# A change to a kernel

A Trainium2 kernel in Tile for eight cores. Each change is traced through the code before it is run; then its result is given, and at the end why.

## The inputs

From the reference program:

~~~python
kernel_name = 'mk_audio_tower_d1_tok_audfeat1024_r4_a05583'
~~~

The reference program's inputs, by name, type and shape, before any split over the cores:

~~~text
x: bfloat16 [64, 125, 128]
L0_tok_W: bfloat16 [256, 256]
L0_tok_b: bfloat16 [256]
L0_tok_gamma: bfloat16 [256]
L0_tok_beta: bfloat16 [256]
L0_attn_Wq: bfloat16 [256, 256]
L0_attn_Wk: bfloat16 [256, 256]
L0_attn_Wv: bfloat16 [256, 256]
L0_attn_Wo: bfloat16 [256, 256]
L0_ffn_router_w: bfloat16 [256, 4]
L0_ffn_router_b: bfloat16 [4]
L0_ffn_w1: bfloat16 [4, 256, 1024]
L0_ffn_w3: bfloat16 [4, 256, 1024]
L0_ffn_w2: bfloat16 [4, 1024, 256]
~~~

## The kernel

This version passes the check below.

~~~python
from types import SimpleNamespace
from concourse import bass, mybir
from concourse.libnrt import (
    PhysicalAddress,
    get_dma_mask_from_physical,
    logical_to_physical_core_id,
)
F32 = mybir.dt.float32
BF16 = mybir.dt.bfloat16
U32 = mybir.dt.uint32
ACT = mybir.ActivationFunctionType
ALU = mybir.AluOpType
AX = mybir.AxisListType
NT = 4
def input_shard_spec():
    return {"x": (("core_a", "core_b", "hbm"), None, None)}
SEM = 0.13
RATX = 2.0
WALL = {"V": 0.06, "S": 0.06, "G": 0.06, "T": 0.02}
class Buf:
    def __init__(self, pool):
        self.pool, self.users, self.slot = pool, [], None
class Op:
    def __init__(self, name, alts, deps, bufs, tab, prio, ready):
        self.name, self.alts, self.deps, self.bufs = name, alts, deps, bufs
        self.tab, self.prio, self.ready, self.flex = tab, prio, ready, prio > 17
        self.start = self.end = self.eng = self.fn = None
class Plan:
    def __init__(self, pools):
        self.pools = pools
        self.ops, self.writers = [], {}
    def op(self, name, alts, r=(), w=(), b=(), tab=None, prio=0.0, ready=0.0):
        deps = set()
        for k in r:
            deps |= set(self.writers[k])
        o = Op(name, alts, deps, list(b), tab, prio, ready)
        for k in w:
            self.writers.setdefault(k, []).append(o)
        for x in b:
            x.users.append(o)
        self.ops.append(o)
        return o
    def run(self, switch_pen=2.0, load=1.283, bias={"V": 0.5, "S": 0.5, "G": 0.0}):
        free = {e: 0.0 for e in "VSGTX"}
        busy = {e: 0.0 for e in "VSGTX"}
        tabs = {None}
        slots = {p: [[] for _ in range(n)] for p, n in self.pools.items()}
        pend = list(self.ops)
        tab_sets = {"sqrt": {"sqrt"}, "ln": {"ln"}, "exp": {"exp", "tanh"}, "silu": {"silu", "tanh"},
                    "tanh": {"exp", "tanh"}}
        done = []
        while pend:
            best = None
            cands = []
            for o in pend:
                if any(d.end is None for d in o.deps):
                    continue
                slot_ready, pick = 0.0, {}
                ok = True
                for x in o.bufs:
                    if x.slot is None:
                        bs = None
                        for i, occ in enumerate(slots[x.pool]):
                            if any(i == v and k.pool == x.pool for k, v in pick.items()):
                                continue
                            if any(u.end is None for u in occ):
                                continue
                            f = max([u.end for u in occ], default=0.0) + SEM * bool(occ)
                            if bs is None or f < bs[0]:
                                bs = (f, i)
                        if bs is None:
                            ok = False
                            break
                        pick[x] = bs[1]
                        slot_ready = max(slot_ready, bs[0])
                if not ok:
                    continue
                alt = None
                for eng, cost, fn in o.alts:
                    rd = max(o.ready, slot_ready)
                    for d in o.deps:
                        rd = max(rd, d.end + (WALL[eng] if d.eng == eng else SEM))
                    sw = eng == "S" and o.tab is not None and o.tab not in tabs
                    st = max(free[eng], rd - (load if sw else 0))
                    c = cost + (load if sw else 0)
                    key = st + c + (bias.get(eng, 0.0) if o.flex else 0.0)
                    if alt is None or key < alt[6]:
                        alt = (st + c, st, eng, c, fn, sw, key)
                cands.append((alt, o, pick))
            if not cands:
                raise ValueError("stuck: " + " ".join(o.name for o in pend if all(d.end is not None for d in o.deps)))
            t0 = min(c[0][1] for c in cands)
            near = [c for c in cands if c[0][1] <= t0 + 0.03]
            eng0 = min(near, key=lambda c: c[0][1])[0][2]
            near = [c for c in near if c[0][2] == eng0]
            (fin, st, eng, cost, fn, sw, _), o, pick = min(
                near, key=lambda c: (c[1].prio + (switch_pen if c[0][5] else 0), c[0][1]))
            if sw:
                tabs = tab_sets[o.tab]
            for x, i in pick.items():
                x.slot = i
                slots[x.pool][i] = x.users
            o.start, o.end, o.eng, o.fn = fin - (cost - (load if sw else 0)), fin, eng, fn
            free[eng] = fin
            busy[eng] += cost
            pend.remove(o)
            done.append(o)
        done.sort(key=lambda o: o.start)
        self.busy = busy
        return done
def plan(K, groups=((0,), (1,), (2, 3)), period=10.0, ffn_off=50.0, unit=1.6, rush=0.0):
    P = Plan({"bk": 7, "y": 1, "sq": 2, "f4": 4, "b2": 12, "ap": 4, "silu": 8, "hT": 4, "kT": 2, "qT": 2,
              "gT": 2, "xn": 2, "xT": 2, "o": 2, "aug": 2})
    SQ2 = 2.0 ** 0.5
    ap = lambda x, *a, **k: K.view(x, *a, **k)
    vcost = lambda n, x=1.0: 0.07 + n / 0.96e3 / x
    scost = lambda n: 0.06 + n / 1.2e3
    gcost = lambda n: 0.19 + n * 1.75e-3
    mm = lambda n: n * 0.066 / 128
    def copies(n, dst, srcf, x=2.0, vonly=False):
        def v():
            K.V.tensor_copy(dst(), srcf())
        def s():
            K.S.activation(dst(), srcf(), ACT.Copy)
        return [("V", vcost(n, x), v)] + ([] if vonly else [("S", scost(n), s)])
    bx = [Buf("bk") for _ in range(2)]
    for h in range(2):
        def f(h=h):
            K.V.tensor_copy(K.xst[:, h].rearrange("p j (t f) -> p j t f", t=8), K.xv[:, h])
        P.op(f"xst{h}", [("V", 0.34, f)], w=[f"xst{h}"], ready=4.2, prio=-20)
        def f(h=h):
            p = ap(bx[h], BF16, 512).rearrange("p (j x) -> p j x", j=8)
            for j in range(8):
                K.T.transpose(p[:, j, :], K.xst[:, h, j, :], K.ident[0:64, 0:64])
        P.op(f"xtr{h}", [("T", 0.45, f)], r=[f"xst{h}"], w=[f"xtr{h}"], b=[bx[h]], prio=-20)
        dst = lambda h=h: K.pT[:, h].rearrange("p b i j -> p i b j")
        srcf = lambda h=h: ap(bx[h], BF16, 512).rearrange("p (j i b) -> p i b j", j=8, i=8)
        P.op(f"pT{h}", copies(512, dst, srcf, x=1.0), r=[f"xtr{h}"], w=["pT"], b=[bx[h]], prio=-20)
    for wi, nm in enumerate(("Wq", "Wk", "Wv", "Wo")):
        pb = Buf("bk")
        pr = (-19, -19, -18, 6)[wi]
        if nm == "Wo":
            for kd in range(2):
                def f(kd=kd):
                    for ko in range(2):
                        K.G.tensor_copy(
                            K.wost[:, kd, ko].rearrange("o (g ms d) -> o g ms d", g=2, ms=4),
                            K.wraw["Wo"][:, ko, :].rearrange("o (ms g d) -> o g ms d", ms=4, g=4)[:, 2 * kd:2 * kd + 2])
                P.op(f"wost{kd}", [("G", 0.5, f)], w=["wost"], ready=6.0, prio=pr)
        def f(nm=nm, pb=pb):
            p = ap(pb, BF16, 512).rearrange("p (k o) -> p k o", k=2)
            for kd in range(2):
                for ko in range(2):
                    src = K.wost[:, kd, ko] if nm == "Wo" else K.wraw[nm][:, ko, kd * 128:(kd + 1) * 128]
                    K.T.transpose(p[:, kd, ko * 128:(ko + 1) * 128], src, K.ident[:])
        P.op(f"wtr{nm}", [("T", 0.4, f)], r=["wost"] if nm == "Wo" else [], w=[f"wtr{nm}"], b=[pb], prio=pr,
             ready=(5.5, 6.0, 6.5, 7.0)[wi])
        P.op(f"wT{nm}", copies(512, lambda nm=nm: K.wT[nm][:].rearrange("p k o -> p (k o)"),
                               lambda pb=pb: ap(pb, BF16, 512)),
             r=[f"wtr{nm}"], w=[f"wT{nm}"], b=[pb], prio=pr)
    def rstd_ops(nm, t, eps, prio):
        def f():
            K.G.tensor_tensor(out=K.s[t][nm + "r"][:], in0=K.s[t][nm + "ve"][:], in1=K.mhalf[:], op=ALU.pow)
        P.op(f"{nm}r{t}", [("G", 0.55, f)], r=[f"{nm}st{t}"], w=[f"{nm}r{t}"], prio=prio)
    def stats_op(nm, t, src, eps, r, b, prio):
        def f():
            s = K.s[t]
            K.V.bn_stats(out=s[nm + "st"][:], in_=src())
            K.V.bn_aggr(out=s[nm + "mv"][:], in_=s[nm + "st"][:])
            K.V.tensor_scalar(out=s[nm + "ve"][:], in0=s[nm + "mv"][:, 1:2], scalar1=eps, scalar2=None, op0=ALU.add)
        P.op(f"{nm}st{t}", [("V", 0.72, f)], r=r, w=[f"{nm}st{t}"], b=b, prio=prio)
    def tr2_ops(nm, t, src, dst, r, w, b_src, b_dst, prio):
        pb = Buf("bk")
        def f():
            p = ap(pb, BF16, 256).rearrange("p (k x) -> p k x", k=2)
            for k in range(2):
                K.T.transpose(p[:, k, :], src()[:, k * 128:(k + 1) * 128], K.ident[:])
        P.op(f"{nm}tr{t}", [("T", 0.2, f)], r=r, w=[f"{nm}tr{t}"], b=[pb, *b_src], prio=prio)
        P.op(f"{nm}ev{t}", copies(256, lambda: dst(), lambda: ap(pb, BF16, 256)), r=[f"{nm}tr{t}"], w=w,
             b=[pb, *b_dst], prio=prio)
    Tk = {}
    for t in range(NT):
        g_of = next(g for g in groups if t in g)
        p0 = t * period
        bp = lambda x, p0=p0: p0 + x
        s = lambda t=t: K.s[t]
        py, xn, xT = Buf("bk"), Buf("xn"), Buf("xT")
        def f(t=t, py=py):
            p = ap(py, F32, 256)
            for h in range(2):
                K.T.matmul(p, K.pT[:, h, 2 * t:2 * t + 2], K.Wt[:, h, :], start=(h == 0), stop=False)
            K.T.matmul(p, K.onesr[:], K.vecs["tok_b"][0:1, :], start=False, stop=True)
        P.op(f"py{t}", [("T", 0.64, f)], r=["pT"], w=[f"py{t}"], b=[py], prio=bp(0))
        stats_op("l1", t, lambda py=py: ap(py, F32, 256), 1e-6, [f"py{t}"], [py], bp(0.5))
        rstd_ops("l1", t, 1e-6, bp(1))
        if t in (0, 1):
            def f(t=t, py=py):
                s = K.s[t]
                K.V.scalar_tensor_tensor(out=s["h1"][:], in0=ap(py, F32, 256), scalar=s["l1mv"][:, 0:1],
                                         in1=K.vecs["tok_gamma"][:], op0=ALU.subtract, op1=ALU.mult)
            P.op(f"h1a{t}", [("V", 0.4, f)], r=[f"l1st{t}"], w=[f"h1a{t}"], b=[py], prio=bp(1))
            def f(t=t):
                s = K.s[t]
                K.V.scalar_tensor_tensor(out=s["h1"][:], in0=s["h1"][:], scalar=s["l1r"][:],
                                         in1=K.vecs["tok_beta"][:], op0=ALU.mult, op1=ALU.add)
            P.op(f"h1{t}", [("V", 0.4, f)], r=[f"h1a{t}", f"l1r{t}"], w=[f"h1{t}"], prio=bp(2))
        else:
            def f(t=t, py=py):
                s = K.s[t]
                K.V.tensor_scalar(out=s["h1"][:], in0=ap(py, F32, 256), scalar1=s["l1mv"][:, 0:1],
                                  scalar2=s["l1r"][:], op0=ALU.subtract, op1=ALU.mult)
            P.op(f"h1a{t}", [("V", 0.4, f)], r=[f"l1st{t}", f"l1r{t}"], w=[f"h1a{t}"], b=[py], prio=bp(1))
            def f(t=t):
                s = K.s[t]
                K.G.tensor_tensor(out=s["h1"][:], in0=s["h1"][:], in1=K.vecs["tok_gamma"][:], op=ALU.mult)
                K.G.tensor_tensor(out=s["h1"][:], in0=s["h1"][:], in1=K.vecs["tok_beta"][:], op=ALU.add)
            P.op(f"h1{t}", [("G", 1.45, f)], r=[f"h1a{t}"], w=[f"h1{t}"], prio=bp(2))
        stats_op("l2", t, lambda t=t: K.s[t]["h1"][:], 1e-5, [f"h1{t}"], [], bp(3))
        rstd_ops("l2", t, 1e-5, bp(3.5))
        def f(E="V", t=t, xn=xn):
            s = K.s[t]
            getattr(K, E).tensor_scalar(out=ap(xn, BF16, 256), in0=s["h1"][:], scalar1=s["l2mv"][:, 0:1],
                              scalar2=s["l2r"][:], op0=ALU.subtract, op1=ALU.mult)
        P.op(f"xn{t}", [("V", 0.35, f)] + ([("G", 0.75, lambda f=f: f("G"))] if t else []), r=[f"l2r{t}", f"l2st{t}"], w=[f"xn{t}"], b=[xn], prio=bp(4))
        tr2_ops("xT", t, lambda xn=xn: ap(xn, BF16, 256), lambda xT=xT: ap(xT, BF16, 256),
                [f"xn{t}"], [f"xT{t}"], [xn], [xT], bp(4.5))
        pq, pv, aug, sq, qT, kT = Buf("bk"), Buf("bk"), Buf("aug"), Buf("sq"), Buf("qT"), Buf("kT")
        xTk = lambda xT=xT: ap(xT, BF16, 256).rearrange("p (k x) -> p k x", k=2)
        def f(pq=pq, xTk=xTk):
            p = ap(pq, F32, 512).rearrange("p (i x) -> p i x", i=2)
            for i, nm in enumerate(("Wq", "Wk")):
                for k in range(2):
                    K.T.matmul(p[:, i], xTk()[:, k, :], K.wT[nm][:, k, :], start=(k == 0), stop=(k == 1))
        P.op(f"pq{t}", [("T", 0.6 if t > 1 else 0.86, f)], r=[f"xT{t}", "wTWq", "wTWk"], w=[f"pq{t}"], b=[pq, xT], prio=bp(6))
        for i in range(2):
            def dst(i=i, aug=aug):
                return K.sl(aug, (K.AQ, K.AK)[i], [[32, 16], [1, 16]])
            def srcf(i=i, pq=pq):
                return ap(pq, F32, 512).rearrange("p (i h d) -> p i h d", i=2, h=16)[:, i]
            def fs(dst=dst, srcf=srcf, i=i):
                K.S.activation(dst(), srcf(), ACT.Copy, scale=(SQ2, -SQ2)[i])
            def fv(dst=dst, srcf=srcf, i=i):
                K.V.tensor_scalar(out=dst(), in0=srcf(), scalar1=(SQ2, -SQ2)[i], scalar2=None, op0=ALU.mult)
            P.op(f"qk{i}{t}", [("S", 0.27, fs), ("V", 0.34, fv)], r=[f"pq{t}"], w=[f"qk{t}"], b=[pq, aug], prio=bp(7))
        def f(pv=pv, xTk=xTk):
            p = ap(pv, F32, 256).rearrange("p (b x) -> p b x", b=2)
            for b in range(2):
                for k in range(2):
                    for s_ in range(2):
                        K.T.matmul(p[64 * s_:64 * s_ + 64, b], xTk()[:, k, b * 64:(b + 1) * 64], K.wv[:, k, s_],
                                   start=(k == 0), stop=(k == 1), tile_position=(0, 64 * s_))
        P.op(f"pv{t}", [("T", 0.55, f)], r=[f"xT{t}", "wTWv"], w=[f"pv{t}"], b=[pv, xT], prio=bp(12))
        for s_ in range(2):
            def f(t=t, pv=pv, s_=s_):
                src = ap(pv, F32, 256).rearrange("p (b g d) -> p b g d", b=2, g=8)
                K.S.activation(K.vblk[t][64 * s_:64 * s_ + 64, :, :, 17 * s_:17 * s_ + 16],
                               src[64 * s_:64 * s_ + 64], ACT.Copy)
            def f2(t=t, pv=pv, s_=s_):
                src = ap(pv, F32, 256).rearrange("p (b g d) -> p b g d", b=2, g=8)
                K.V.tensor_copy(K.vblk[t][64 * s_:64 * s_ + 64, :, :, 17 * s_:17 * s_ + 16],
                                src[64 * s_:64 * s_ + 64])
            P.op(f"v{s_}{t}", [("S", 0.27, f), ("V", 0.34, f2)], r=[f"pv{t}"], w=[f"v{t}"], b=[pv], prio=bp(13))
        def sqf(eng):
            def f(aug=aug, sq=sq):
                qk = K.sl(aug, K.AQ, [[542, 2], [32, 16], [1, 16]])
                (K.V if eng == "V" else K.G).tensor_tensor(
                    out=ap(sq, F32, 512).rearrange("p (i h d) -> p i h d", i=2, h=16), in0=qk, in1=qk, op=ALU.mult)
            return f
        P.op(f"sq{t}", [("V", 0.6, sqf("V"))] + ([("G", 1.15, sqf("G"))] if t else []), r=[f"qk{t}"], w=[f"sq{t}"],
             b=[aug, sq], prio=bp(7.5))
        def f(t=t, sq=sq, aug=aug):
            V, s = K.V, K.s[t]
            n, one_m, al = s["n"], s["one_m"], s["al"]
            V.tensor_reduce(out=n[:], in_=ap(sq, F32, 512).rearrange("p (i h d) -> p i h d", i=2, h=16),
                            axis=AX.X, op=ALU.add)
        P.op(f"n{t}", [("V", 0.6, f)], r=[f"sq{t}"], w=[f"n{t}"], b=[sq], prio=bp(8))
        def one(V, s, sl):
            V.tensor_scalar(out=s["one_m"][:], in0=s["n"][:], scalar1=-0.5, scalar2=1.0, op0=ALU.mult, op1=ALU.add)
        def nhl(V, s, sl):
            nhi = sl(K.AQ + 16, [[544, 2], [32, 16]])
            V.tensor_copy(nhi, s["n"][:])
            V.tensor_tensor(out=sl(K.AQ + 17, [[544, 2], [32, 16]]), in0=s["n"][:], in1=nhi, op=ALU.subtract)
        def flags(V, s, sl):
            for o_, op_ in ((23, ALU.is_ge), (24, ALU.is_le)):
                V.tensor_scalar(out=sl(K.AQ + o_, [[K.AR + (1 if o_ == 23 else -1), 2], [32, 16]]), in0=s["one_m"][:],
                                scalar1=0.0, scalar2=1e15, op0=op_, op1=ALU.mult)
        def rec(V, s, sl):
            V.reciprocal(s["al"][:], s["one_m"][:])
        def clip(V, s, sl):
            V.tensor_scalar(out=s["al"][:], in0=s["al"][:], scalar1=1e18, scalar2=-1e18, op0=ALU.min, op1=ALU.max)
        def ahl(V, s, sl):
            hi = sl(K.AQ + 20, [[K.AR, 2], [32, 16]])
            V.tensor_copy(hi, s["al"][:])
            V.tensor_copy(sl(K.AQ + 21, [[K.AR + 1, 2], [32, 16]]), hi)
            V.tensor_tensor(out=sl(K.AQ + 22, [[K.AR - 1, 2], [32, 16]]), in0=s["al"][:], in1=hi, op=ALU.subtract)
        def seq(*fs, t=t, aug=aug):
            def run(E="V"):
                for f_ in fs:
                    f_(getattr(K, E), K.s[t], lambda o_, d: K.sl(aug, o_, d))
            return run
        if t == 0:
            P.op(f"feat{t}", [("V", 1.4, seq(one, nhl, rec, flags, clip, ahl))], r=[f"n{t}", f"qk{t}", f"sq{t}"],
                 w=[f"feat{t}"], b=[aug], prio=bp(8.5))
        else:
            P.op(f"feat{t}", [("V", 0.5, seq(one, rec))], r=[f"n{t}"], w=[f"fA{t}"], prio=bp(8.4))
            f = seq(clip, ahl)
            P.op(f"fC{t}", [("V", 0.6, f), ("G", 1.0, lambda f=f: f("G"))], r=[f"fA{t}", f"qk{t}", f"sq{t}"],
                 w=[f"feat{t}"], b=[aug], prio=bp(8.5))
            f = seq(nhl, flags)
            P.op(f"fB{t}", [("V", 0.45, f), ("G", 1.0, lambda f=f: f("G"))], r=[f"fA{t}", f"qk{t}", f"sq{t}"],
                 w=[f"feat{t}"], b=[aug], prio=bp(8.5))
        for i in range(3):
            pb = Buf("bk")
            def f(i=i, pb=pb, aug=aug):
                p = ap(pb, BF16, 512).rearrange("p (m x) -> p m x", m=4)
                for m in range(4):
                    K.T.transpose(p[:, m, :], K.sl(aug, (K.AQ, K.AK, K.AR)[i] + 128 * m, [[1, 128]]), K.ident[:])
            P.op(f"aT{i}{t}", [("T", 0.35 if t > 1 else 0.43, f)], r=[f"feat{t}", f"qk{t}"], w=[f"aT{i}{t}"], b=[pb, aug], prio=bp(9.5))
            if i == 0:
                dst = lambda qT=qT: ap(qT, BF16, 512)
                srcf = lambda pb=pb: ap(pb, BF16, 512)
            else:
                dst = lambda kT=kT, i=i: ap(kT, BF16, 1024).rearrange(
                    "p (m b i j) -> p m b i j", m=4, b=2, i=2)[:, :, :, i - 1, :]
                srcf = lambda pb=pb: ap(pb, BF16, 512).rearrange("p (m b j) -> p m b j", m=4, b=2)
            P.op(f"aE{i}{t}", copies(512, dst, srcf), r=[f"aT{i}{t}"], w=[f"kq{t}"], b=[pb, qT if i == 0 else kT],
                 prio=bp(10))
        Tt, sT, sT1, gp, rat, wgt = Buf("f4"), Buf("b2"), Buf("b2"), Buf("b2"), Buf("b2"), Buf("b2")
        Tk[t] = Tt
        T3 = lambda Tt=Tt: ap(Tt, F32, 1024).rearrange("p (h j) -> p h j", h=16)
        b3 = lambda x: ap(x, BF16, 1024).rearrange("p (h j) -> p h j", h=16)
        for gp_ in range(2):
            pss = [Buf("bk") for _ in range(2)]
            def f(gp_=gp_, pss=pss, qT=qT, kT=kT):
                q_ = ap(qT, BF16, 512).rearrange("p (m x) -> p m x", m=4)
                k_ = ap(kT, BF16, 1024).rearrange("p (m b x) -> p m b x", m=4, b=2)
                for m in range(4):
                    for b in range(2):
                        for gi in range(2):
                            g = 2 * gp_ + gi
                            p = ap(pss[gi], F32, 512).rearrange("p (m x) -> p m x", m=4)
                            K.T.matmul(p[64 * b:64 * b + 64, m], q_[32 * g:32 * g + 32, m, 64 * b:64 * b + 64],
                                       k_[32 * g:32 * g + 32, m, b], start=True, stop=True,
                                       tile_position=(32 * g, 64 * b))
            P.op(f"S{gp_}{t}", [("T", 0.54, f)], r=[f"kq{t}"], w=[f"S{gp_}{t}"], b=[*pss, qT, kT],
                 prio=bp(11 + 0.3 * gp_))
            for gi in range(2):
                g, ps, Ap = 2 * gp_ + gi, pss[gi], Buf("ap")
                def f(ps=ps, Ap=Ap):
                    K.S.activation(ap(Ap, F32, 256).rearrange("p (m j) -> p m j", m=4),
                                   ap(ps, F32, 512).rearrange("p (m i j) -> p m i j", m=4, i=2)[:, :, 0, :], ACT.Relu)
                P.op(f"A{g}{t}", [("S", 0.27, f)], r=[f"S{gp_}{t}"], w=[f"A{g}{t}"], b=[ps, Ap],
                     prio=bp(11.2 + 0.3 * g))
                def f(g=g, ps=ps, Ap=Ap, T3=T3):
                    K.V.scalar_tensor_tensor(
                        out=T3()[:, 4 * g:4 * g + 4],
                        in0=ap(ps, F32, 512).rearrange("p (m i j) -> p m i j", m=4, i=2)[:, :, 1, :], scalar=1.0e6,
                        in1=ap(Ap, F32, 256).rearrange("p (m j) -> p m j", m=4), op0=ALU.min, op1=ALU.mult)
                P.op(f"T{g}{t}", [("V", 0.34, f)], r=[f"A{g}{t}"], w=[f"T{t}", f"T{g // 2}{t}h"], b=[ps, Ap, Tt],
                     prio=bp(11.4 + 0.3 * g))
        K.bufs[t] = dict(Tt=Tt, sT=sT, sT1=sT1, gp=gp, rat=rat, wgt=wgt)
    for gi, grp in enumerate(groups):
        pg = max(grp) * period
        parts = [(0, 16)] if min(grp) > 0 else [(0, 8), (8, 16)]
        for t in grp:
            B = K.bufs[t]
            for hf in range(2):
                sl_ = slice(512 * hf, 512 * hf + 512)
                for nm, bias in (("sT", 0.0), ("sT1", 1.0)):
                    def f(B=B, nm=nm, bias=bias, sl_=sl_):
                        K.S.activation(ap(B[nm], BF16, 1024)[:, sl_], ap(B["Tt"], F32, 1024)[:, sl_], ACT.Sqrt,
                                       bias=bias)
                    rr = [f"T{hf}{t}h"] + [f"T{o}" for o in grp if o < t] + [f"T0{o}h" for o in grp]
                    P.op(f"{nm}{hf}{t}", [("S", 0.53, f)], r=rr, w=[f"sq{nm}{t}", f"sqh{hf}{t}"], b=[B["Tt"], B[nm]],
                         tab="sqrt", prio=pg + 13 + 0.1 * (t - grp[0]))
            for h0, h1 in parts:
                q = f"{t}.{h0}"
                n_ = (h1 - h0) * 64
                rr = [f"sqsT{t}", f"sqsT1{t}"] if len(parts) == 1 else [f"sqh{h0 // 8}{t}"]
                def f(B=B, h0=h0, h1=h1):
                    b3 = lambda x: ap(x, BF16, 1024).rearrange("p (h j) -> p h j", h=16)[:, h0:h1]
                    K.V.tensor_tensor(out=b3(B["gp"]), in0=b3(B["sT"]), in1=b3(B["sT1"]), op=ALU.add)
                P.op(f"gp{q}", [("V", vcost(n_, 2), f)], r=rr, w=[f"gp{q}"], b=[B["sT"], B["sT1"], B["gp"]],
                     prio=pg + 14)
                def f(B=B, t=t, h0=h0, h1=h1):
                    V, s = K.V, K.s[t]
                    gp = ap(B["gp"], BF16, 1024).rearrange("p (h j) -> p h j", h=16)[:, h0:h1]
                    f1, f2 = K.f1[:, h0:h1], K.f2[:, h0:h1]
                    V.tensor_tensor(out=f1, in0=gp[:, :, 0:32], in1=gp[:, :, 32:64], op=ALU.min)
                    V.tensor_tensor(out=f2, in0=f1[:, :, 0:16], in1=f1[:, :, 16:32], op=ALU.min)
                    V.tensor_reduce(out=s["gm"][:, h0:h1], in_=f2, axis=AX.X, op=ALU.min)
                    with K.nc.allow_low_precision(reason="a row scale, which cancels in the normalisation"):
                        V.reciprocal(s["rg"][:, h0:h1], s["gm"][:, h0:h1])
                P.op(f"gm{q}", [("V", 0.5 + n_ * 0.00075, f)], r=[f"gp{q}"], w=[f"gm{q}"], b=[B["gp"]], prio=pg + 14.5)
                def f(E="V", B=B, t=t, h0=h0, h1=h1):
                    b3 = lambda x: ap(x, BF16, 1024).rearrange("p (h j) -> p h j", h=16)[:, h0:h1]
                    getattr(K, E).tensor_tensor(
                        out=b3(B["rat"]), in0=b3(B["gp"]),
                        in1=K.s[t]["rg"][:, h0:h1].unsqueeze(2).to_broadcast([128, h1 - h0, 64]), op=ALU.mult)
                P.op(f"rat{q}", [("V", vcost(n_, RATX), f)] + ([("G", 1.95, lambda f=f: f("G"))] if t else []),
                     r=[f"gm{q}"], w=[f"rat{q}"], b=[B["gp"], B["rat"]], prio=pg + 15)
        for t in grp:
            B = K.bufs[t]
            B["Ls"] = Buf("f4")
            for h0, h1 in parts:
                def f(B=B, h0=h0, h1=h1):
                    c = slice(64 * h0, 64 * h1)
                    K.S.activation(ap(B["Ls"], F32, 1024)[:, c], ap(B["rat"], BF16, 1024)[:, c], ACT.Ln)
                P.op(f"Ls{t}.{h0}", [("S", 0.1 + (h1 - h0) * 0.0533, f)], r=[f"rat{o}.{h0}" for o in grp],
                     w=[f"Ls{t}.{h0}", f"Ls{t}"], b=[B["Ls"], B["rat"]], tab="ln", prio=pg + 16)
        for t in grp:
            B = K.bufs[t]
            for h0, h1 in parts:
                def f(B=B, h0=h0, h1=h1):
                    c = slice(64 * h0, 64 * h1)
                    K.S.activation(ap(B["wgt"], BF16, 1024)[:, c], ap(B["Ls"], F32, 1024)[:, c], ACT.Exp, scale=-2.0)
                P.op(f"wgt{t}.{h0}", [("S", 0.1 + (h1 - h0) * 0.0533, f)], r=[f"Ls{o}" for o in grp],
                     w=[f"wgt{t}.{h0}"], b=[B["Ls"], B["wgt"]], tab="exp", prio=pg + 17)
        for t in grp:
            B = K.bufs[t]
            p0 = max(pg, t * period)
            bp = lambda x, p0=p0: p0 + x
            pb, po, wTt, o, oT, pw = Buf("bk"), Buf("bk"), Buf("b2"), Buf("o"), Buf("o"), Buf("bk")
            xn2 = Buf("xn")
            for h0, h1 in parts:
                def f(pb=pb, B=B, h0=h0, h1=h1):
                    p = ap(pb, BF16, 1024).rearrange("p (i x) -> p i x", i=8)
                    w_ = ap(B["wgt"], BF16, 1024).rearrange("p (i x) -> p i x", i=8)
                    for i in range(h0 // 2, h1 // 2):
                        K.T.transpose(p[:, i, :], w_[:, i, :], K.ident[:])
                P.op(f"wtrn{t}.{h0}", [("T", 0.045 * (h1 - h0), f)], r=[f"wgt{t}.{h0}"], w=[f"wtrn{t}.{h0}"],
                     b=[pb, B["wgt"]], prio=bp(18))
                c = slice(64 * h0, 64 * h1)
                P.op(f"wTt{t}.{h0}", copies((h1 - h0) * 64, lambda wTt=wTt, c=c: ap(wTt, BF16, 1024)[:, c],
                                            lambda pb=pb, c=c: ap(pb, BF16, 1024)[:, c]),
                     r=[f"wtrn{t}.{h0}"], w=[f"wTt{t}.{h0}"], b=[pb, wTt], prio=bp(18.5))
                def f(t=t, po=po, wTt=wTt, h0=h0, h1=h1):
                    p = ap(po, F32, 272).rearrange("p (h d) -> p h d", h=16)
                    w_ = ap(wTt, BF16, 1024).rearrange("p (i x) -> p i x", i=8)
                    for i in range(h0 // 2, h1 // 2):
                        for b in range(2):
                            K.T.matmul(p[64 * b:64 * b + 64, 2 * i:2 * i + 2, :], w_[:, i, 64 * b:64 * b + 64],
                                       K.vblk[t][:, b, i, :], start=True, stop=True, tile_position=(0, 64 * b))
                P.op(f"po{t}.{h0}", [("T", 0.033 * (h1 - h0), f)], r=[f"wTt{t}.{h0}", f"v{t}"], w=[f"po{t}"],
                     b=[po, wTt], prio=bp(19))
            def f(t=t, po=po, o=o):
                s = K.s[t]
                p = ap(po, F32, 272).rearrange("p (h d) -> p h d", h=16)
                K.V.reciprocal(s["rs"][:], p[:, :, 16])
                K.V.tensor_tensor(out=ap(o, BF16, 256).rearrange("p (h d) -> p h d", h=16), in0=p[:, :, 0:16],
                                  in1=s["rs"][:].unsqueeze(2).to_broadcast([128, 16, 16]), op=ALU.mult)
            P.op(f"o{t}", [("V", 0.65, f)], r=[f"po{t}"], w=[f"o{t}"], b=[po, o], prio=bp(19.5))
            tr2_ops("oT", t, lambda o=o: ap(o, BF16, 256), lambda oT=oT: ap(oT, BF16, 256),
                    [f"o{t}"], [f"oT{t}"], [o], [oT], bp(20))
            def f(pw=pw, oT=oT):
                for k in range(2):
                    K.T.matmul(ap(pw, F32, 256), ap(oT, BF16, 256)[:, k * 128:(k + 1) * 128], K.wT["Wo"][:, k, :],
                               start=(k == 0), stop=(k == 1))
            P.op(f"pw{t}", [("T", 0.3, f)], r=[f"oT{t}", "wTWo"], w=[f"pw{t}"], b=[pw, oT], prio=bp(20.5))
            def f(t=t, pw=pw):
                s = K.s[t]
                K.V.tensor_tensor(out=s["h2"][:], in0=ap(pw, F32, 256), in1=s["h1"][:], op=ALU.add)
            P.op(f"h2{t}", [("V", 0.35, f)], r=[f"pw{t}", f"h1{t}"], w=[f"h2{t}"], b=[pw], prio=bp(21))
            stats_op("l3", t, lambda t=t: K.s[t]["h2"][:], 1e-5, [f"h2{t}"], [], bp(21.2))
            rstd_ops("l3", t, 1e-5, bp(21.5))
            def f(E="V", t=t, xn2=xn2):
                s = K.s[t]
                getattr(K, E).tensor_scalar(out=ap(xn2, BF16, 256), in0=s["h2"][:], scalar1=s["l3mv"][:, 0:1],
                                  scalar2=s["l3r"][:], op0=ALU.subtract, op1=ALU.mult)
            P.op(f"xn2{t}", [("V", 0.35, f)] + ([("G", 0.75, lambda f=f: f("G"))] if t else []), r=[f"l3r{t}"], w=[f"xn2{t}"], b=[xn2], prio=bp(22))
            tr2_ops("x2", t, lambda xn2=xn2: ap(xn2, BF16, 256), lambda t=t: K.s[t]["x2T"][:].rearrange("p k x -> p (k x)"),
                    [f"xn2{t}"], [f"x2T{t}"], [xn2], [], bp(22.5))
            pr, pg_, gT = Buf("bk"), Buf("bk"), Buf("gT")
            def f(t=t, pr=pr):
                x2T = K.s[t]["x2T"]
                p = ap(pr, F32, 4)
                for k in range(2):
                    K.T.matmul(p, x2T[:, k, :], K.rw[:, k, :], start=(k == 0), stop=False)
                K.T.matmul(p, K.onesr[:], K.rb[:], start=False, stop=True)
            P.op(f"pr{t}", [("T", 0.2, f)], r=[f"x2T{t}"], w=[f"pr{t}"], b=[pr], prio=bp(22.6))
            def f(t=t, pr=pr):
                V, s = K.V, K.s[t]
                V.tensor_copy(s["lg"][:, 0:4], ap(pr, F32, 4))
                V.max(out=s["mx"][:], in_=s["lg"][:])
                V.max_index(out=s["ix"][:], in_max=s["mx"][:], in_values=s["lg"][:])
                V.tensor_tensor(out=s["dl"][:], in0=s["mx"][:, 0:1], in1=s["mx"][:, 1:2], op=ALU.subtract)
                V.tensor_copy(s["ixf"][:], s["ix"][:, 0:2])
            P.op(f"rt{t}", [("V", 0.65, f)], r=[f"pr{t}"], w=[f"rt{t}"], b=[pr], prio=bp(22.7))
            def f(t=t):
                s = K.s[t]
                K.S.activation(s["th"][:], s["dl"][:], ACT.Tanh, scale=0.5)
            P.op(f"th{t}", [("S", 0.15, f)], r=[f"rt{t}"], w=[f"th{t}"], tab="tanh", prio=bp(22.8))
            def f(E="V", t=t):
                V, s = getattr(K, E), K.s[t]
                th, g1, gate, gate2, ixf, gb = (s[k] for k in ("th", "g1", "gate", "gate2", "ixf", "gb"))
                V.tensor_scalar(out=g1[:, 0:1], in0=th[:], scalar1=0.5, scalar2=0.5, op0=ALU.mult, op1=ALU.add)
                V.tensor_scalar(out=g1[:, 1:2], in0=th[:], scalar1=-0.5, scalar2=0.5, op0=ALU.mult, op1=ALU.add)
                V.tensor_scalar(out=gate[:], in0=K.iota4[:], scalar1=ixf[:, 0:1], scalar2=g1[:, 0:1],
                                op0=ALU.is_equal, op1=ALU.mult)
                V.tensor_scalar(out=gate2[:], in0=K.iota4[:], scalar1=ixf[:, 1:2], scalar2=g1[:, 1:2],
                                op0=ALU.is_equal, op1=ALU.mult)
                V.tensor_tensor(out=gb[:], in0=gate[:], in1=gate2[:], op=ALU.add)
            P.op(f"gb{t}", [("V", 0.75, f)] + ([("G", 1.15, lambda f=f: f("G"))] if t else []), r=[f"th{t}", f"rt{t}"], w=[f"gb{t}"], prio=bp(22.9))
            def f(t=t, pg_=pg_):
                gb = K.s[t]["gb"]
                p = ap(pg_, F32, 512).rearrange("p (e x) -> p e x", e=4)
                for e in range(4):
                    K.T.matmul(p[:, e, :], gb[:, e:e + 1].to_broadcast([128, 128]), K.ident[:], start=True, stop=True)
            P.op(f"pg{t}", [("T", 0.35, f)], r=[f"gb{t}"], w=[f"pg{t}"], b=[pg_], prio=bp(23))
            P.op(f"gT{t}", copies(512, lambda gT=gT: ap(gT, BF16, 512), lambda pg_=pg_: ap(pg_, F32, 512), x=1.0),
                 r=[f"pg{t}"], w=[f"gT{t}"], b=[pg_, gT], prio=bp(23.2))
            for k in range(2):
                def f(t=t, k=k, gT=gT):
                    s = K.s[t]
                    K.V.tensor_tensor(out=s["xg"][:, :, k, :], in0=ap(gT, BF16, 512).rearrange("p (e x) -> p e x", e=4),
                                      in1=s["x2T"][:, k, :].unsqueeze(1).to_broadcast([128, 4, 128]), op=ALU.mult)
                P.op(f"xg{k}{t}", [("V", 0.34, f)], r=[f"gT{t}", f"x2T{t}"], w=[f"xg{t}"], b=[gT], prio=bp(23.4))
    for t in range(NT):
        yp = Buf("y")
        for u in range(8):
            e, fg = divmod(u, 2)
            pf = t * period + ffn_off + u * unit
            pa, pb, sl_, hT = Buf("bk"), Buf("bk"), Buf("silu"), Buf("hT")
            for nm, buf in (("a", pa), ("b", pb)):
                def f(t=t, nm=nm, buf=buf, e=e, fg=fg):
                    s = K.s[t]
                    p = ap(buf, F32, 512).rearrange("p (f x) -> p f x", f=4)
                    for f_ in range(4):
                        for k in range(2):
                            c0 = (fg * 4 + f_) * 128
                            w_ = (K.w1s if nm == "a" else K.w3s)[e]
                            rhs = s["x2T"][:, k, :] if nm == "a" else s["xg"][:, e, k, :]
                            K.T.matmul(p[:, f_, :], w_[:, k, c0:c0 + 128], rhs, start=(k == 0), stop=(k == 1))
                lag = t * 8 + u - 7
                lagk = [f"fb{lag // 8}_{lag % 8}"] if nm == "a" and lag >= 0 else []
                prev = f"f{nm}{t}_{u - 1}" if u else f"f{nm}{t - 1}_7"
                P.op(f"{nm}{t}_{u}", [("T", mm(1024), f)],
                     r=([f"x2T{t}"] if nm == "a" else [f"xg{t}"]) + ([prev] if t or u else []) + lagk,
                     w=[f"f{nm}{t}_{u}"], b=[buf], prio=pf, ready=8.0 + 4.8 * e)
            def f(pa=pa, sl_=sl_):
                K.S.activation(ap(sl_, BF16, 512), ap(pa, F32, 512), ACT.Silu)
            P.op(f"si{t}_{u}", [("S", 0.48, f)], r=[f"fa{t}_{u}"], w=[f"si{t}_{u}"], b=[pa, sl_], tab="silu",
                 prio=pf + 0.1)
            def f(pb=pb, sl_=sl_, hT=hT):
                K.V.tensor_tensor(out=ap(hT, BF16, 512), in0=ap(pb, F32, 512), in1=ap(sl_, BF16, 512), op=ALU.mult)
            P.op(f"h{t}_{u}", [("V", 0.6, f)], r=[f"si{t}_{u}", f"fb{t}_{u}"] + ([f"h{t}_{u - 1}" if u else f"h{t - 1}_7"] if t or u else []), w=[f"h{t}_{u}"], b=[pb, sl_, hT],
                 prio=pf + 0.2)
            def f(u=u, e=e, fg=fg, yp=yp, hT=hT):
                for f_ in range(4):
                    K.T.matmul(ap(yp, F32, 256), ap(hT, BF16, 512)[:, f_ * 128:f_ * 128 + 128],
                               K.w2s[e][:, fg * 4 + f_, :], start=(u == 0 and f_ == 0), stop=(u == 7 and f_ == 3))
            P.op(f"y{t}_{u}", [("T", mm(1024), f)], r=[f"h{t}_{u}"] + ([f"y{t}_{u - 1}"] if u else []), w=[f"y{t}_{u}"],
                 b=[yp, hT], prio=pf + 0.3, ready=11.0 + 4.8 * e)
        def f(t=t, yp=yp):
            s = K.s[t]
            K.V.tensor_tensor(out=s["fin"][:], in0=ap(yp, F32, 256), in1=s["h2"][:], op=ALU.add)
        P.op(f"fin{t}", [("V", 0.35, f)], r=[f"y{t}_7", f"h2{t}"], w=[f"fin{t}"], b=[yp], prio=t * period)
        def f(t=t):
            K.send(t)
        P.op(f"send{t}", [("G", 1.5, f)], r=[f"fin{t}"], w=[f"send{t}"], prio=t * period)
    return P
def kernel(tc, ins, outs):
    nc = tc.nc
    out = outs[0]
    x = ins["x"]
    W = ins["L0_tok_W"]
    w1 = ins["L0_ffn_w1"]
    w3 = ins["L0_ffn_w3"]
    w2 = ins["L0_ffn_w2"]
    V, S, G, T, SY = nc.vector, nc.scalar, nc.gpsimd, nc.tensor, nc.sync
    ET = mybir.EngineType
    K = SimpleNamespace(nc=nc, V=V, S=S, G=G, T=T, bufs={})
    P = plan(K)
    order = P.run()
    with (
        tc.sbuf_pool(name="const", bufs=1) as cp,
        tc.psum_pool(name="ps", bufs=1) as pp,
    ):
        xs = cp.tile([64, 2048], BF16, name="xs")
        V.memset(xs[32:64, 13 * 128:], 0.0)
        main = bass.AP(tensor=x, offset=0, ap=[[2048, 7], [16000, 8], [1, 2048]])
        SY.dma_start(out=xs[0:56, :], in_=main)
        SY.dma_start(out=xs[56:64, 0:13 * 128], in_=x[:, 112:125, :].rearrange("b t f -> b (t f)"))
        K.Wt = Wt = cp.tile([128, 2, 256], BF16, name="Wt")
        S.dma_start(out=Wt[:], in_=W[:].rearrange("(k p) e -> p k e", p=128))
        K.vecs = vecs = {}
        for nm in ("tok_b", "tok_gamma", "tok_beta"):
            vt = cp.tile([128, 256], BF16, name="v_" + nm)
            S.dma_start(out=vt[:], in_=ins["L0_" + nm][:].unsqueeze(0).to_broadcast([128, 256]))
            vecs[nm] = vt
        K.wraw = wraw = {}
        for nm in ("Wq", "Wk", "Wv", "Wo"):
            t_ = cp.tile([128, 2, 256], BF16, name="raw_" + nm)
            SY.dma_start(out=t_[:], in_=ins["L0_attn_" + nm][:].rearrange("(k p) d -> p k d", p=128))
            wraw[nm] = t_
        K.rw = rw = cp.tile([128, 2, 4], BF16, name="rw")
        SY.dma_start(out=rw[:], in_=ins["L0_ffn_router_w"][:].rearrange("(k p) e -> p k e", p=128))
        K.rb = rb = cp.tile([1, 4], BF16, name="rb")
        SY.dma_start(out=rb[:], in_=ins["L0_ffn_router_b"][:].unsqueeze(0))
        K.w1s, K.w3s, K.w2s = [], [], []
        for e in range(4):
            a = cp.tile([128, 2, 1024], BF16, name=f"w1_{e}")
            SY.dma_start(out=a[:], in_=w1[e].rearrange("(k p) f -> p k f", p=128))
            b = cp.tile([128, 2, 1024], BF16, name=f"w3_{e}")
            SY.dma_start(out=b[:], in_=w3[e].rearrange("(k p) f -> p k f", p=128))
            c = cp.tile([128, 8, 256], BF16, name=f"w2_{e}")
            SY.dma_start(out=c[:], in_=w2[e].rearrange("(k p) d -> p k d", p=128))
            K.w1s.append(a)
            K.w3s.append(b)
            K.w2s.append(c)
        K.ident = ident = cp.tile([128, 128], BF16, name="ident")
        G.memset(ident[:], 1.0)
        G.affine_select(out=ident[:], in_=ident[:], compare_op=ALU.is_equal, fill=0.0, base=0,
                        pattern=[[-1, 128]], channel_multiplier=1)
        K.onesr = onesr = cp.tile([1, 128], BF16, name="onesr")
        G.memset(onesr[:], 1.0)
        K.mhalf = mhalf = cp.tile([128, 1], F32, name="mhalf")
        G.memset(mhalf[:], -0.5)
        K.iota4 = iota4 = cp.tile([128, 4], F32, name="iota4")
        for e in range(4):
            G.memset(iota4[:, e:e + 1], float(e))
        K.AQ, K.AK, K.AR = AQ, AK, AR = 0, 542, 1088
        slots = {"aug": [], "bk": [], "y": []}
        for i in range(P.pools["aug"]):
            a = cp.tile([128, 1632], BF16, name=f"aug{i}")
            V.memset(a[:].bitcast(F32), 0.0)
            slots["aug"].append(a)
        def sl(buf, off, dims):
            base = slots["aug"][buf if isinstance(buf, int) else buf.slot][:]
            return bass.AP(tensor=base.tensor, offset=base.offset + off, ap=[base.ap[0], *dims])
        for i in range(P.pools["aug"]):
            V.memset(sl(i, AQ + 18, [[32, 16], [1, 2]]), 0.5)
            V.memset(sl(i, AK + 16, [[32, 16], [1, 2]]), 0.5)
        K.sl = sl
        K.vblk = []
        for i in range(NT):
            v = cp.tile([128, 2, 8, 34], BF16, name=f"vblk{i}")
            G.memset(v[:].bitcast(F32), 0.0)
            G.memset(v[0:64, :, :, 16:17], 1.0)
            G.memset(v[64:128, :, :, 33:34], 1.0)
            K.vblk.append(v)
        sizes = {"sq": 2048, "f4": 4096, "b2": 2048, "ap": 1024, "silu": 1024, "hT": 1024, "kT": 2048, "qT": 1024,
                 "gT": 1024, "xn": 512, "xT": 512, "o": 512}
        for p_, nbytes in sizes.items():
            dt = F32 if p_ in ("sq", "f4", "ap") else BF16
            slots[p_] = [cp.tile([128, nbytes // (4 if dt == F32 else 2)], dt, name=f"{p_}_{i}")
                         for i in range(P.pools[p_])]
        for p_ in ("bk", "y"):
            slots[p_] = [pp.tile([128, 512], F32, name=f"{p_}{i}") for i in range(P.pools[p_])]
        def view(buf, dt, n):
            base = slots[buf.pool][buf.slot]
            if buf.pool in ("bk", "y") and dt == BF16:
                return base[:].bitcast(BF16)[:, 0:n]
            return base[:, 0:n]
        K.view = view
        K.pT = cp.tile([128, 2, 8, 8, 8], BF16, name="pT")
        K.xv = xs[:].rearrange("p (h t j f) -> p h j t f", h=2, t=8, j=8)
        K.xst = cp.tile([64, 2, 8, 128], BF16, name="xst")
        K.wost = cp.tile([128, 2, 2, 128], BF16, name="wost")
        K.wT = {nm: cp.tile([128, 2, 256], BF16, name="T_" + nm) for nm in ("Wq", "Wk", "Wv", "Wo")}
        K.wv = K.wT["Wv"][:].rearrange("p k (m s g d) -> p k s g m d", m=2, s=2, g=4)
        K.f1 = cp.tile([128, 16, 32], BF16, name="f1")
        K.f2 = cp.tile([128, 16, 16], BF16, name="f2")
        K.s = []
        for t in range(NT):
            d = {}
            for nm, shape, dt in (
                ("l1st", [128, 6], F32), ("l1mv", [128, 2], F32), ("l1ve", [128, 1], F32), ("l1r", [128, 1], F32),
                ("l2st", [128, 6], F32), ("l2mv", [128, 2], F32), ("l2ve", [128, 1], F32), ("l2r", [128, 1], F32),
                ("l3st", [128, 6], F32), ("l3mv", [128, 2], F32), ("l3ve", [128, 1], F32), ("l3r", [128, 1], F32),
                ("h1", [128, 256], F32), ("h2", [128, 256], F32), ("n", [128, 2, 16], F32),
                ("one_m", [128, 2, 16], F32), ("al", [128, 2, 16], F32), ("gm", [128, 16], F32),
                ("rg", [128, 16], BF16), ("rs", [128, 16], F32), ("x2T", [128, 2, 128], BF16),
                ("lg", [128, 8], F32), ("mx", [128, 8], F32), ("ix", [128, 8], U32), ("ixf", [128, 2], F32),
                ("dl", [128, 1], F32), ("th", [128, 1], F32), ("g1", [128, 2], F32), ("gate", [128, 4], F32),
                ("gate2", [128, 4], F32), ("gb", [128, 4], BF16), ("xg", [128, 4, 2, 128], BF16),
                ("fin", [128, 256], BF16),
            ):
                d[nm] = cp.tile(shape, dt, name=f"{nm}_{t}")
            G.memset(d["lg"][:, 4:8], -3.0e38)
            K.s.append(d)
        land = cp.tile([128, 8, NT, 256], BF16, name="land")
        ov = out[:].rearrange("b p d -> (b p) d").rearrange("(r t p) d -> t p r d", r=8, t=NT)
        with (
            tc.collective(replica_groups=[list(range(8))], shared_outs=[land[:]], sems=NT) as cc,
            tc.manual_schedule(engines={ET.Activation, ET.DVE, ET.PE, ET.Pool}),
        ):
            def send(t):
                fin = K.s[t]["fin"]
                for arm in tc.SwitchCoreId([ET.Pool, ET.SP], n=256):
                    r = arm.logical % 8
                    base = arm.logical - r
                    phys = [logical_to_physical_core_id(base + i, arm.node_id_4, trn_type="TRN2") for i in range(8)]
                    masks = [get_dma_mask_from_physical(phys[i], phys[0]) if i else 0 for i in range(8)]
                    if r:
                        pa0 = PhysicalAddress.from_phys(phys[0], node_id=arm.node_id_4)
                        cc.remote_dma(land[:, r, t, :], fin[:], remote_sem=cc.sems[t], pid=pa0.pnc,
                                      routing_id=pa0.rid, dma_engine_mask=masks[r])
                    else:
                        if t == 0:
                            cc.wait_entry_barrier(synchronizes=[land[:]])
                        SY.dma_start(out=ov[t][:, 0, :], in_=fin[:])
                        cc.wait_inc(cc.sems[t], sum(bin(m).count("1") for m in masks), acquire=[land[:, :, t, :]])
                        SY.dma_start(out=ov[t][:, 1:8, :], in_=land[:, 1:8, t, :])
            K.send = send
            for o in order:
                o.fn()
~~~

## The check

Each version is built for the chip and then run in the instruction-level simulator with its race detector on. The run must end, and the outputs must be finite and agree with the reference within bounds. A version can fail by a data race, a semaphore race, a deadlock, NaN or inf, wrong values, a read of memory that it has not written, or a refusal by the build. The simulator fills memory that was never written with NaN and refuses most reads of bytes that still belong to an earlier tile. Tile gives a tile its slot at its first write; tiles of one tag take their slots in the order in which the code first writes them, while other ready work may be reordered; a deadlock over slots is found when the kernel is built.

## Change 1, to the kernel above

~~~diff
--- before.py
+++ after.py
@@ -160,15 +160,15 @@
              r=[f"wtr{nm}"], w=[f"wT{nm}"], b=[pb], prio=pr)
     def rstd_ops(nm, t, eps, prio):
         def f():
-            K.G.tensor_tensor(out=K.s[t][nm + "r"][:], in0=K.s[t][nm + "ve"][:], in1=K.mhalf[:], op=ALU.pow)
+            K.G.tensor_scalar(out=K.s[t][nm + "r"][:], in0=K.s[t][nm + "mv"][:, 1:2], scalar1=eps, scalar2=-0.5,
+                              op0=ALU.add, op1=ALU.pow)
         P.op(f"{nm}r{t}", [("G", 0.55, f)], r=[f"{nm}st{t}"], w=[f"{nm}r{t}"], prio=prio)
     def stats_op(nm, t, src, eps, r, b, prio):
         def f():
             s = K.s[t]
             K.V.bn_stats(out=s[nm + "st"][:], in_=src())
             K.V.bn_aggr(out=s[nm + "mv"][:], in_=s[nm + "st"][:])
-            K.V.tensor_scalar(out=s[nm + "ve"][:], in0=s[nm + "mv"][:, 1:2], scalar1=eps, scalar2=None, op0=ALU.add)
-        P.op(f"{nm}st{t}", [("V", 0.72, f)], r=r, w=[f"{nm}st{t}"], b=b, prio=prio)
+        P.op(f"{nm}st{t}", [("V", 0.54, f)], r=r, w=[f"{nm}st{t}"], b=b, prio=prio)
     def tr2_ops(nm, t, src, dst, r, w, b_src, b_dst, prio):
         pb = Buf("bk")
         def f():
@@ -266,7 +266,10 @@
                 (K.V if eng == "V" else K.G).tensor_tensor(
                     out=ap(sq, F32, 512).rearrange("p (i h d) -> p i h d", i=2, h=16), in0=qk, in1=qk, op=ALU.mult)
             return f
-        P.op(f"sq{t}", [("V", 0.6, sqf("V"))] + ([("G", 1.15, sqf("G"))] if t else []), r=[f"qk{t}"], w=[f"sq{t}"],
+        def sqs(aug=aug, sq=sq):
+            K.S.activation(ap(sq, F32, 512).rearrange("p (i h d) -> p i h d", i=2, h=16),
+                           K.sl(aug, K.AQ, [[542, 2], [32, 16], [1, 16]]), ACT.Square)
+        P.op(f"sq{t}", [("V", 0.6, sqf("V")), ("S", 0.53, sqs)] + ([("G", 1.15, sqf("G"))] if t else []), r=[f"qk{t}"], w=[f"sq{t}"],
              b=[aug, sq], prio=bp(7.5))
         def f(t=t, sq=sq, aug=aug):
             V, s = K.V, K.s[t]
@@ -377,10 +380,10 @@
                 q = f"{t}.{h0}"
                 n_ = (h1 - h0) * 64
                 rr = [f"sqsT{t}", f"sqsT1{t}"] if len(parts) == 1 else [f"sqh{h0 // 8}{t}"]
-                def f(B=B, h0=h0, h1=h1):
+                def f(E="V", B=B, h0=h0, h1=h1):
                     b3 = lambda x: ap(x, BF16, 1024).rearrange("p (h j) -> p h j", h=16)[:, h0:h1]
-                    K.V.tensor_tensor(out=b3(B["gp"]), in0=b3(B["sT"]), in1=b3(B["sT1"]), op=ALU.add)
-                P.op(f"gp{q}", [("V", vcost(n_, 2), f)], r=rr, w=[f"gp{q}"], b=[B["sT"], B["sT1"], B["gp"]],
+                    getattr(K, E).tensor_tensor(out=b3(B["gp"]), in0=b3(B["sT"]), in1=b3(B["sT1"]), op=ALU.add)
+                P.op(f"gp{q}", [("V", vcost(n_, 2), f)] + ([("G", 1.95, lambda f=f: f("G"))] if t else []), r=rr, w=[f"gp{q}"], b=[B["sT"], B["sT1"], B["gp"]],
                      prio=pg + 14)
                 def f(B=B, t=t, h0=h0, h1=h1):
                     V, s = K.V, K.s[t]
@@ -614,8 +617,6 @@
                         pattern=[[-1, 128]], channel_multiplier=1)
         K.onesr = onesr = cp.tile([1, 128], BF16, name="onesr")
         G.memset(onesr[:], 1.0)
-        K.mhalf = mhalf = cp.tile([128, 1], F32, name="mhalf")
-        G.memset(mhalf[:], -0.5)
         K.iota4 = iota4 = cp.tile([128, 4], F32, name="iota4")
         for e in range(4):
             G.memset(iota4[:, e:e + 1], float(e))
@@ -665,9 +666,9 @@
         for t in range(NT):
             d = {}
             for nm, shape, dt in (
-                ("l1st", [128, 6], F32), ("l1mv", [128, 2], F32), ("l1ve", [128, 1], F32), ("l1r", [128, 1], F32),
-                ("l2st", [128, 6], F32), ("l2mv", [128, 2], F32), ("l2ve", [128, 1], F32), ("l2r", [128, 1], F32),
-                ("l3st", [128, 6], F32), ("l3mv", [128, 2], F32), ("l3ve", [128, 1], F32), ("l3r", [128, 1], F32),
+                ("l1st", [128, 6], F32), ("l1mv", [128, 2], F32), ("l1r", [128, 1], F32),
+                ("l2st", [128, 6], F32), ("l2mv", [128, 2], F32), ("l2r", [128, 1], F32),
+                ("l3st", [128, 6], F32), ("l3mv", [128, 2], F32), ("l3r", [128, 1], F32),
                 ("h1", [128, 256], F32), ("h2", [128, 256], F32), ("n", [128, 2, 16], F32),
                 ("one_m", [128, 2, 16], F32), ("al", [128, 2, 16], F32), ("gm", [128, 16], F32),
                 ("rg", [128, 16], BF16), ("rs", [128, 16], F32), ("x2T", [128, 2, 128], BF16),
~~~

### Trace

1. The hunks in order.
   - `rstd_ops`: the Pool `tensor_tensor` pow over `ve` and `mhalf` becomes one Pool `tensor_scalar` over `mv[:, 1:2]`, add then pow.
   - `stats_op`: the add that wrote `ve` goes; planned cost falls from 0.72 to 0.54.
   - `sq{t}`: gains a ScalarE alternative, `ACT.Square`, from `aug` into `sq`.
   - `gp{q}`: takes an engine argument and gains a Pool alternative when `t` is nonzero.
   - `mhalf` and its memset go.
   - The `l1ve`, `l2ve`, `l3ve` tiles go. No semaphore, pool size or bank is edited.

2. Are any readers of the removed names left? `"ve"` was formed only in `stats_op` and `rstd_ops`, both rewritten. `K.mhalf` was read only in `rstd_ops`. The feature code uses `one_m`, `al` and `n`. No lookup can raise a KeyError or AttributeError. SBUF use falls.

3. Who writes `mv[:, 1:2]` before Pool reads it? `K.V.bn_aggr(out=s[nm + "mv"][:], ...)` writes both columns: mean in 0, variance in 1, as the removed line also took it. The rstd op has `r=[f"{nm}st{t}"]`, so the plan puts it after the stats op.
   - For t=0 and nm=l1 the order is py0, l1st0, l1r0. The t=3 l3 trip has the same form, on its own `l3mv_3`.
   - The manual schedule fixes queue order. The cross-engine wait is generated from the read of the tile `mv`, which now stands directly in the Pool instruction.
   - Each `mv` tile is written once, so no later writer can overtake the Pool read. `h1a` and `xn` only read `mv`.

4. Is the new Pool operand form legal? Input and output are fp32 `[128,1]` in SBUF, scalars are immediates, and nothing is in PSUM. Pool already runs pow in the old line, and two-op `tensor_scalar` is an offered Pool form in `xn`, `gb`, `clip` and `flags`. The exact pair add and pow in a Pool `tensor_scalar` is not printed elsewhere, and the Trainium skill does not say whether that pair is accepted. No printed line refuses it; a small doubt stays.

5. Are the values equal? Old: ve = var + eps, then ve ** -0.5. New: (var + eps) ** -0.5. The `eps` passed to `rstd_ops` is 1e-6 for l1 and 1e-5 for l2 and l3, matching the `stats_op` calls pair by pair. Had they differed, the result would shift, because `eps` was formerly unused in `rstd_ops`; they do not. With variance at or above 0 the base is positive, so pow gives no NaN.

6. The Square alternative. Input is `K.sl(aug, K.AQ, [[542, 2], [32, 16], [1, 16]])`.
   - First element is at offset 0, the start of k at 542, and the last at 542 + 480 + 15 = 1037, inside a row of 1632. Dim 0 is `base.ap[0]`, the partition step, so the free steps stay in the row.
   - Output is `ap(sq, F32, 512)` as (2,16,16) = 512 fp32, 2048 bytes, the whole `sq` slot. Shapes agree.
   - Both `qk0` and `qk1` are writers under key `qk{t}`, so all 512 inputs are written first. Both operands are in SBUF, which ScalarE can read and write.

7. Does Square change the numbers? The ScalarE page of the Trainium skill describes fp32 evaluation and lists square at a 1-ulp generation budget. The product of two bf16 values fits in fp32, so `n` changes at most by rounding noise. `nhl` then splits `n` into bf16 parts, far coarser.

8. Could Square meet a wrong activation table? The page warns that a missing function gives a wrong result without a fault, and that a back-end pass puts a load before each activation needing one. The kernel's `tab` field only drives planned cost; it emits no load. `tab=None` can therefore make the plan optimistic in time but does not select a table by itself. Closed as a timing matter.

9. Same-engine neighbours for Square: `qk` may be a ScalarE Copy into the same `aug`, followed by ScalarE Square. The plan leaves `WALL["S"]`, but safety rests on generated semaphores for the overlapping accesses. `sl` builds its AP on `base.tensor`, so the access names the aug tile. The next writers, `feat0` at t=0 and `fB` and `fC` for the other t, list `sq{t}` in `r`, and they write offsets 16 to 24 of each 32-wide group, while Square reads 0 to 15.

10. The Pool `gp`. For t=1, group (1,) has `parts = [(0, 16)]`; the op reads `sT` and `sT1` of 1024 bf16 and writes `gp`. `rr` is `sqsT1` and `sqsT11`, each with two half writers, so both halves are done. The names stay apart: `f"sq{nm}{t}"` gives `sqsT1` for nm=sT, t=1, and also begins nm=sT1 at t=0, whose key is `sqsT10`. For t=2 and 3 the pattern is the same with `sqsT2`, `sqsT12`.

11. Closure check: `lambda f=f: f("G")` binds the gp function before `f` is redefined for gm. B, h0 and h1 are defaults, so a late call uses the right tile. The V alternative calls `o.fn()` with E="V". Group 0 gets no Pool choice because `t` is 0. Pool adds partition by partition, and `gm` on V waits through `gp`; `rat` on Pool reads the same partitions its cores wrote. The shared `f1`, `f2` stay V-only.

12. Do the new costs reorder the plan unsafely? Each slot reuse demands every old user has an end, and the start of the op that takes the slot is at least that end plus SEM; a table load moves only the load earlier, as `o.start` is `fin` less the cost without load. Sorting by start thus keeps producers before their readers, and old slot users before the op that takes the slot. PSUM groups lie inside one op, save `y`, whose ops are chained and own their bank.

13. Could the planner end in `raise ValueError("stuck...`? The buffer lists are unchanged: `sq` and `gp` take the same slots whichever engine runs. A changed greedy order could exhaust `bk` (7) or `aug` (2) in principle, but no cycle follows from the printed lines: holders such as `pb` wait on `si`, whose `a` op runs from the earlier-ready `x2T`. The full greedy run is not reproduced here, so a residue stays.

14. Forecast: no fault follows. The riskiest new access is Pool's read of `mv[:, 1:2]`; it closes through `r=[f"{nm}st{t}"]` and the `bn_aggr` write. Remaining doubts, in order, are refusal of add/pow on Pool and a stuck plan. A pass is expected.

Verdict before the run: it passes the check (chance of passing: 83 in 100).

### Result

The version was refused by the build.

~~~text
AssertionError: tensor_scalar on nc.gpsimd: op0=add and op1=pow must each be one of bypass, add, subtract, mult, max, min, is_equal, is_gt, is_ge, is_le, is_lt, the Pool engine's TENSOR_SCALAR op set (neuron-cc: NCC_IXCG966 "Instruction engine check failed (Pool)"; a bit-vector op pair is a Vector-engine-only form there, NCC_IBIR766). not_equal and the bit-vector ops run on nc.vector.tensor_scalar; divide, pow, mod and abs_max on neither engine's tensor_scalar
~~~

## Trying a fix

The build refuses `K.G.tensor_scalar` in `rstd_ops`: of `op0=ALU.add, op1=ALU.pow`, only add is in the printed Pool set, and the message says pow runs on neither engine's `tensor_scalar`. The change set this off by folding the old Pool `tensor_tensor` pow into that call; step 4 of the trace left the pair as a small doubt. The repair must raise variance plus eps to -0.5 without a `tensor_scalar` pow. An add on Pool into the `r` tile, then `tensor_tensor` pow in place with `mhalf`, does that and keeps the add off VectorE and the `ve` tiles gone. The line and memset of `mhalf` must return. The other printed Pool `tensor_scalar` pairs, in `xn`, `xn2`, `gb`, `clip` and `flags`, use only listed operations.

~~~diff
--- before.py
+++ after.py
@@ -161,6 +161,7 @@
     def rstd_ops(nm, t, eps, prio):
         def f():
-            K.G.tensor_scalar(out=K.s[t][nm + "r"][:], in0=K.s[t][nm + "mv"][:, 1:2], scalar1=eps, scalar2=-0.5,
-                              op0=ALU.add, op1=ALU.pow)
+            r_ = K.s[t][nm + "r"]
+            K.G.tensor_scalar(out=r_[:], in0=K.s[t][nm + "mv"][:, 1:2], scalar1=eps, scalar2=None, op0=ALU.add)
+            K.G.tensor_tensor(out=r_[:], in0=r_[:], in1=K.mhalf[:], op=ALU.pow)
         P.op(f"{nm}r{t}", [("G", 0.55, f)], r=[f"{nm}st{t}"], w=[f"{nm}r{t}"], prio=prio)
     def stats_op(nm, t, src, eps, r, b, prio):
@@ -618,4 +619,6 @@
         K.onesr = onesr = cp.tile([1, 128], BF16, name="onesr")
         G.memset(onesr[:], 1.0)
+        K.mhalf = mhalf = cp.tile([128, 1], F32, name="mhalf")
+        G.memset(mhalf[:], -0.5)
         K.iota4 = iota4 = cp.tile([128, 4], F32, name="iota4")
         for e in range(4):
~~~

Pool now gets a listed add and the `tensor_tensor` pow that the passing kernel used. Both instructions name the same `r` tile and partitions, so the wait between them is generated, and readers follow the second write. `mhalf` holds 4 bytes per partition. The planned cost stays 0.55, so the plan is that of change 1. What remains is a second fault hidden by the early refusal, in ScalarE `Square`, Pool `gp` or the changed order. Chance of passing: 87 in 100.

The patched version passed the check.

The run confirms that the split into a Pool add and a `tensor_tensor` pow cures the refusal, and that the rest of change 1 passes with it. Which engine the plan picked for `sq` and `gp` is not shown, so the run does not prove that the ScalarE `Square` or the Pool `gp` was ever issued. The patched version was not run on a chip. No order is added beyond the pow following its own add and the memset of `mhalf`. The patch gives up the single fused Pool instruction. The planned cost 0.55 was chosen for one instruction; no other printed `tensor_scalar` uses pow.

## Why change 1 failed

An op is legal in a Pool `tensor_scalar` only if that instruction's own op set holds it, which the build checks and its message supplies. Before the change these lines were protected because the pow stood in a Pool `tensor_tensor`, with `mhalf` as second operand and the eps already added on the Vector engine.

On a chip. The build refuses this version, so no program exists and nothing reaches a chip.

The trace in hindsight. Step 4 went wrong. It reached the right instruction and wrote that the pair add and pow "is not printed elsewhere", then carried on with "a small doubt". Its support was the old pow line and the two-op forms in `xn`, `gb`, `clip` and `flags`. The old line is a `tensor_tensor`, and none of the cited `tensor_scalar` uses contains pow. An op accepted in one instruction was thus taken as evidence for another.

The printed code gave a hint: a whole tile `mhalf`, filled with -0.5, existed only so that pow could take a tensor operand. The code alone does not prove the rule.

Step 14 named this refusal as the first remaining doubt but weighed it too low, so its "no fault follows" and its expected pass were false. Its second doubt, a stuck plan, did not come true: the patched version has the same planned ops, costs and dependences as change 1, and it passed.

To carry over. When a change fuses ops into a Pool `tensor_scalar`, check each op against that instruction's own op set; pow in a Pool `tensor_tensor` does not show that `tensor_scalar` takes it. By the message, moving the call to the Vector engine's `tensor_scalar` would not help with pow either. A constant tile kept only to feed one op is a reason to ask why an immediate was not used.
